# Layer 1: destination indices loaded as one row, converted on ScalarE and spread over the partitions by a TensorE product; PSUM banks reassigned

A Trainium2 kernel in raw Bass, reviewed for correctness before it was run.

## The reference

~~~python
import numpy as np
import jax
import jax.numpy as jnp
def _softmax(x, axis=-1):
    return jax.nn.softmax(x, axis=axis)
def _gelu(x):
    return jax.nn.gelu(x, approximate=True)
def _silu(x):
    return jax.nn.silu(x)
def _sigmoid(x):
    return jax.nn.sigmoid(x)
def _layernorm(x, axis=-1, eps=1e-05):
    m = jnp.mean(x, axis=axis, keepdims=True)
    v = jnp.var(x, axis=axis, keepdims=True)
    return (x - m) / jnp.sqrt(v + eps)
def _scatter_add(tgt, idx, src, axis=0):
    return tgt.at[idx].add(src)
def _segment_sum(src, seg, n):
    return jax.ops.segment_sum(src, seg, n)
kernel_name = 'mk_gnn_resnorm_d2_gnn_r8_3ecc0a'
def setup_inputs(seed: int=0):
    np.random.seed(seed)
    _w = jnp.asarray
    def _rec_inputs():
        import jax
        import jax.numpy as jnp
        _gk = jax.random.key(seed)
        x = -0.000202 + 1 * jax.random.normal(jax.random.fold_in(_gk, 1), (6250, 128), jnp.float32)
        _s = jax.random.randint(jax.random.fold_in(_gk, 2), (100000,), 0, 6250, jnp.int32)
        _d = jax.random.randint(jax.random.fold_in(_gk, 3), (100000,), 0, 6250, jnp.int32)
        _loop = jnp.arange(6250, dtype=jnp.int32)
        src = jnp.concatenate([_s, _d, _loop])
        dst = jnp.concatenate([_d, _s, _loop])
        _o = jnp.argsort(dst, stable=True)
        src = src[_o]
        dst = dst[_o]
        edge_attr_128 = -4.21973e-05 + 0.999841 * jax.random.normal(jax.random.fold_in(_gk, 11), (206250, 128), jnp.float32)
        edge_attr_16 = 0.000196303 + 1.00016 * jax.random.normal(jax.random.fold_in(_gk, 12), (206250, 16), jnp.float32)
        edge_weight1 = jax.random.uniform(jax.random.fold_in(_gk, 14), (206250, 1), jnp.float32, 0.0, 0.999999)
        return (x, src, dst, edge_attr_128, edge_attr_16, edge_weight1)
    x, src, dst, edge_attr_128, edge_attr_16, edge_weight1 = _rec_inputs()
    def _L0_gnn_setup():
        import jax, jax.numpy as jnp
        import numpy as np
        H, C = (4, 32)
        NEG_SLOPE = 0.2
        LN_EPS = 1e-05
        N_NODES = 6250
        N_EDGES = 200000
        IN_CH = 128
        EDGE_DIM = 16
        key = jax.random.key(seed)
        ks = jax.random.split(key, 10)
        sc = 0.1
        return {'x': jax.random.normal(ks[0], (N_NODES, IN_CH), jnp.float32), 'edge_index': jax.random.randint(ks[1], (2, N_EDGES), 0, N_NODES, jnp.int32), 'edge_attr': jax.random.normal(ks[2], (N_EDGES, EDGE_DIM), jnp.float32), 'W_lin': jax.random.normal(ks[3], (H * C, IN_CH), jnp.float32) * sc, 'W_edge': jax.random.normal(ks[4], (H * C, EDGE_DIM), jnp.float32) * sc, 'att_src': jax.random.normal(ks[5], (1, H, C), jnp.float32) * sc, 'att_dst': jax.random.normal(ks[6], (1, H, C), jnp.float32) * sc, 'att_edge': jax.random.normal(ks[7], (1, H, C), jnp.float32) * sc, 'bias': jnp.zeros((H * C,), jnp.float32), 'ln_gamma': jnp.ones((H * C,), jnp.float32), 'ln_beta': jnp.zeros((H * C,), jnp.float32)}
    _L0_gnn_all = _L0_gnn_setup()
    _L0_gnn_in = {k: v for k, v in _L0_gnn_all.items() if k in ('W_lin', 'W_edge', 'att_src', 'att_dst', 'att_edge', 'bias', 'ln_gamma', 'ln_beta')}
    del _L0_gnn_all
    def _L1_gnn_setup():
        import jax, jax.numpy as jnp
        import numpy as np
        N_NODES = 6250
        N_EDGES = 75000
        HIDDEN = 128
        N_HEADS = 8
        HEAD_DIM = HIDDEN // N_HEADS
        key = jax.random.key(seed)
        ks = jax.random.split(key, 7)
        x = jax.random.normal(ks[0], (N_NODES, HIDDEN), dtype=jnp.float32)
        w_ij = jax.random.normal(ks[1], (N_EDGES, HIDDEN), dtype=jnp.float32)
        edge_index = jax.random.randint(ks[2], (2, N_EDGES), 0, N_NODES, dtype=jnp.int64)
        cutoff = jax.random.uniform(ks[3], (N_EDGES, 1), dtype=jnp.float32)
        scale = 1.0 / np.sqrt(HIDDEN)
        Wq = jax.random.normal(ks[4], (HIDDEN, HIDDEN), dtype=jnp.float32) * scale
        Wk = jax.random.normal(ks[5], (HIDDEN, HIDDEN), dtype=jnp.float32) * scale
        Wv = jax.random.normal(ks[6], (HIDDEN, HIDDEN), dtype=jnp.float32) * scale
        return {'x': x, 'w_ij': w_ij, 'edge_index': edge_index, 'cutoff': cutoff, 'Wq': Wq, 'Wk': Wk, 'Wv': Wv}
    _L1_gnn_all = _L1_gnn_setup()
    _L1_gnn_in = {k: v for k, v in _L1_gnn_all.items() if k in ('Wq', 'Wk', 'Wv')}
    del _L1_gnn_all
    return {'x': x, 'src': src, 'dst': dst, 'edge_attr_128': edge_attr_128, 'edge_attr_16': edge_attr_16, 'edge_weight1': edge_weight1, 'L0_gnn_W_lin': _L0_gnn_in['W_lin'], 'L0_gnn_W_edge': _L0_gnn_in['W_edge'], 'L0_gnn_att_src': _L0_gnn_in['att_src'], 'L0_gnn_att_dst': _L0_gnn_in['att_dst'], 'L0_gnn_att_edge': _L0_gnn_in['att_edge'], 'L0_gnn_bias': _L0_gnn_in['bias'], 'L0_gnn_ln_gamma': _L0_gnn_in['ln_gamma'], 'L0_gnn_ln_beta': _L0_gnn_in['ln_beta'], 'L1_gnn_Wq': _L1_gnn_in['Wq'], 'L1_gnn_Wk': _L1_gnn_in['Wk'], 'L1_gnn_Wv': _L1_gnn_in['Wv']}
def reference(x, src, dst, edge_attr_128, edge_attr_16, edge_weight1, L0_gnn_W_lin, L0_gnn_W_edge, L0_gnn_att_src, L0_gnn_att_dst, L0_gnn_att_edge, L0_gnn_bias, L0_gnn_ln_gamma, L0_gnn_ln_beta, L1_gnn_Wq, L1_gnn_Wk, L1_gnn_Wv):
    import jax
    import jax.numpy as jnp
    def _L0_gnn_ref(x, edge_index, edge_attr, W_lin, W_edge, att_src, att_dst, att_edge, bias, ln_gamma, ln_beta):
        import jax, jax.numpy as jnp
        import numpy as np
        H, C = (4, 32)
        NEG_SLOPE = 0.2
        LN_EPS = 1e-05
        N_NODES = 6250
        N_EDGES = 200000
        IN_CH = 128
        EDGE_DIM = 16
        N = x.shape[0]
        src, dst = (edge_index[0], edge_index[1])
        xl = (x @ W_lin.T).reshape(N, H, C)
        ef = (edge_attr @ W_edge.T).reshape(-1, H, C)
        x_j = xl[src]
        x_i = xl[dst]
        alpha = (x_i * att_src).sum(-1) + (x_j * att_dst).sum(-1) + (ef * att_edge).sum(-1)
        alpha = jax.nn.leaky_relu(alpha, NEG_SLOPE)
        amax = jax.ops.segment_max(alpha, dst, num_segments=N)
        e = jnp.exp(alpha - amax[dst])
        denom = jax.ops.segment_sum(e, dst, num_segments=N)
        alpha = e / (denom[dst] + 1e-16)
        msg = x_j * alpha[..., None]
        out = jax.ops.segment_sum(msg, dst, num_segments=N)
        out = out.reshape(N, H * C) + bias
        out = out + x
        mu = out.mean(-1, keepdims=True)
        var = ((out - mu) ** 2).mean(-1, keepdims=True)
        out = (out - mu) / jnp.sqrt(var + LN_EPS) * ln_gamma + ln_beta
        return jax.nn.elu(out)
    def _L1_gnn_ref(x, w_ij, edge_index, cutoff, Wq, Wk, Wv):
        import jax, jax.numpy as jnp
        import numpy as np
        N_NODES = 6250
        N_EDGES = 75000
        HIDDEN = 128
        N_HEADS = 8
        HEAD_DIM = HIDDEN // N_HEADS
        n = x.shape[0]
        q = (x @ Wq.T).reshape(n, N_HEADS, HEAD_DIM)
        k = (x @ Wk.T).reshape(n, N_HEADS, HEAD_DIM)
        v = (x @ Wv.T).reshape(n, N_HEADS, HEAD_DIM)
        src = edge_index[0]
        dst = edge_index[1]
        q_i = q[dst]
        k_j = k[src]
        v_j = v[src]
        w = w_ij.reshape(-1, N_HEADS, HEAD_DIM)
        alpha = jnp.sum(q_i * w * k_j, axis=-1) / jnp.sqrt(jnp.float32(HEAD_DIM))
        alpha = alpha * cutoff
        msgs = alpha[..., None] * v_j
        out = jax.ops.segment_sum(msgs, dst, num_segments=n)
        return out.reshape(n, HIDDEN)
    edge_index = jnp.stack([src, dst])
    x = _layernorm(x + _L0_gnn_ref(x, edge_index, edge_attr_16, L0_gnn_W_lin, L0_gnn_W_edge, L0_gnn_att_src, L0_gnn_att_dst, L0_gnn_att_edge, L0_gnn_bias, L0_gnn_ln_gamma, L0_gnn_ln_beta), axis=-1)
    x = _layernorm(x + _L1_gnn_ref(x, edge_attr_128, edge_index, edge_weight1, L1_gnn_Wq, L1_gnn_Wk, L1_gnn_Wv), axis=-1)
    return x
_drawn_inputs = setup_inputs
def setup_inputs(seed=0):
    import zlib
    import numpy as np
    out = dict(_drawn_inputs(seed))
    spreads = {'L0_gnn_bias': (0.0, 0.1), 'L0_gnn_ln_gamma': (1.0, 0.2), 'L0_gnn_ln_beta': (0.0, 0.1)}
    factors = {}
    for name, (base, spread) in spreads.items():
        noise = np.random.default_rng([zlib.crc32(name.encode()), seed]).standard_normal(out[name].shape)
        drawn = base * np.exp(spread * noise) if base else spread * noise
        out[name] = jnp.asarray(drawn.astype(out[name].dtype))
    for name, factor in factors.items():
        out[name] = (out[name] * factor).astype(out[name].dtype)
    return out
~~~

## The kernel before

This version passed the check below.

Parts that the change does not touch are left out, as marked.

~~~python
import numpy as np
import concourse.bass as bass
from concourse import mybir
F32 = mybir.dt.float32
BF16 = mybir.dt.bfloat16
I32 = mybir.dt.int32
ALU = mybir.AluOpType
ACT = mybir.ActivationFunctionType
AX = mybir.AxisListType
P = 128
NODES, FEAT = 6250, 128
EDGES = 206250
HEADS0, HEADS1 = 4, 8
EDGE_DIM = 16
GROUP = 8
CHUNK_GROUPS = 12
CHUNK_TILES = GROUP * CHUNK_GROUPS
RUNS = P // HEADS0
RUN = CHUNK_TILES * P // RUNS
RUN_TILES = RUN // P
TILES = -(-EDGES // P)
CHUNKS = -(-TILES // CHUNK_TILES)
# ... lines 23 to 25 left out
LAST_TILES = TILES - (CHUNKS - 1) * CHUNK_TILES
LAST_GROUPS = -(-LAST_TILES // GROUP)
NODE_BLOCKS = -(-(NODES + P) // P)
NODE_ROWS = NODE_BLOCKS * P
MROW = FEAT + HEADS0
XROW = MROW + HEADS0
PARTS = 3
WIN = 42
KWIN = PARTS * WIN
PASS_MUL, PASS_SHIFT = 25, 10
MAX_PASSES = (NODES * PASS_MUL >> PASS_SHIFT) + 1
BATCH = 5
BATCHES = NODE_BLOCKS // BATCH
RING_COLS = 2 * CHUNK_TILES * XROW
LN_EPS = 1e-5
SLOPE = 0.2
NEG = -1e30
assert KWIN <= P and PASS_MUL * WIN >= 1 << PASS_SHIFT and GROUP * EDGE_DIM == P and CHUNKS % 2 == 1 and BATCHES % 2 == 0
assert RUN_TILES * RUNS == CHUNK_TILES and LAST_GROUPS % 2 == 0
def counter(eng, name):
    reg = eng.alloc_register(name)
    eng.reg_mov(reg, 0)
# ... lines 48 to 59 left out
def program(nc, xT, xpad, src_idx0, src_tile, dst_tile, dst_row, dst_runs, base_rep, last_rep, base_row,
            ea_turned, ea, ew, w_linT, w_lin, att, w_edge, att_edge, wqkvT, rows, ident, iota, node_of, own_tile, sel, sel_heads, fold,
            out):
    S = nc.alloc_semaphore
    def sb(name, shape, dt=F32):
        return nc.alloc_sbuf_tensor(name, shape, dt).ap()
    x_table = nc.dram_tensor("x_table", [NODE_ROWS, XROW], F32, kind="Internal").ap()
    ai_table = nc.dram_tensor("ai_table", [NODE_ROWS, PARTS, HEADS0], BF16, kind="Internal").ap()
    q_table = nc.dram_tensor("q_table", [NODE_ROWS, PARTS, FEAT], BF16, kind="Internal").ap()
    kv_table = nc.dram_tensor("kv_table", [NODE_ROWS, 2 * FEAT], F32, kind="Internal").ap()
# ... lines 70 to 91 left out
    psum = nc.alloc_psum_tensor("psum", [P, 8 * 512], F32).ap()
# ... lines 93 to 112 left out
    AI = NODE_BLOCKS * HEADS0
# ... lines 114 to 129 left out
    PIECE_PAIRS = 5
    PIECES = NODE_BLOCKS // (2 * PIECE_PAIRS)
    PIECE_NODES = 2 * PIECE_PAIRS * P
    LOADS = ((0, 1), (1, 3), (3, PIECES))
    assert PIECES * PIECE_NODES == NODE_ROWS and at + 4 * AI <= RING_COLS
    pair_ps = [psum[:, (2 + j) * 512:(2 + j) * 512 + 2 * W0] for j in range(PIECE_PAIRS)]
    with nc.Block() as block:
# ... lines 137 to 165 left out
        def _(pe):
            pe.wait_ge(weights_in, 96)
            pe.matmul(bank[0][:, 0:2 * HEADS0], w_lin_sb, att_sb, start=True, stop=True)
            pe.matmul(bank[1][:, 0:HEADS0], w_edge_sb, att_edge_sb, start=True, stop=True).then_inc(folded, 1)
            pe.wait_ge(folded_sb, 1)
            def piece(i):
# ... lines 172 to 183 left out
        def _(act):
            act.sem_inc(rows_copied, PIECE_PAIRS)
            for i in range(PIECES):
                for j in range(PIECE_PAIRS):
# ... lines 188 to 190 left out
                    act.activation(pair[:, :, 0:FEAT], made[:, :, 0:FEAT], ACT.Copy)
                    act.activation(pair[:, :, MROW:XROW], made[:, :, FEAT:FEAT + HEADS0], ACT.Copy).then_inc(rows_copied, 1)
        @block.vector
        def _(dve):
# ... lines 195 to 197 left out
            dve.wait_ge(folded, 1)
            dve.tensor_copy(rhs0[:, FEAT:W0], bank[0][:, 0:2 * HEADS0]).then_inc(folded_sb, 1)
            dve.tensor_tensor(out=we_att.rearrange("p (t h) -> p t h", h=HEADS0),
                              in0=bank[1][:, 0:HEADS0].unsqueeze(1).to_broadcast([P, GROUP, HEADS0]),
# ... lines 202 to 244 left out
def layer0(nc, S, sb, shared):
    k = shared
    GP = GROUP * P
# ... lines 248 to 255 left out
    ROWS = CHUNK_GROUPS * HEADS0
# ... lines 257 to 313 left out
    HALF = CHUNK_GROUPS // 2
    STEPS = 5
    run_ends = [ahead[:, RUN - 1:RUN], cols[:, 0:1], cols[:, 1:2]]
    with nc.Block() as block:
        @block.sync
        def _(sp):
# ... lines 320 to 322 left out
            with sp.Fori(0, CHUNKS) as s:
# ... lines 324 to 332 left out
                with sp.Fori(0, passes) as r:
                    with sp.Fori(0, HALF) as g:
# ... lines 335 to 337 left out
                        for u in range(2):
                            sp.wait_ge(dst_used, 2 * v + u + 1)
                            sp.dma_start(dst_all[u], k["dst_row"][0:1, bass.DynSlice((first_group + u) * GP, GP)]
                                         .to_broadcast([P, GP])).then_inc(dst_in[u], 16)
                            sp.wait_ge(scores_added, 2 * v + u + 1)
                            sp.dma_start(ai_win[:, bass.DynSlice((2 * g + u) * (ROWS + HEADS0), HEADS0)],
# ... lines 344 to 347 left out
        def _(pool):
            ALL = 16 * CHUNK_TILES
# ... lines 350 to 364 left out
            PAIRS = CHUNKS // 2 - 1
# ... lines 366 to 373 left out
        def _(pe):
# ... lines 375 to 387 left out
            def scores_group(d, g):
                pe.wait_ge(onehotT_made, d * CHUNK_GROUPS + g + 1)
                pe.wait_ge(ai_in[g % 2], 16 * (d * HALF + g // 2 + 1))
                for half in range(2):
# ... lines 392 to 394 left out
            def close_scores(s):
                for half in range(2):
                    last = pe.matmul(dst_ps[:, half * 512:(half + 1) * 512], zeros[:, 0:ROWS], zeros, start=False, stop=True)
                last.then_inc(scores_summed, 1)
                wait_here(pe, dst_copied, s + 1, pe_gate)
                for t in range(GROUP):
                    last = pe.transpose(dst_turned[:, t * ROWS:(t + 1) * ROWS], dst_scores[:, t * P:(t + 1) * P],
# ... lines 402 to 425 left out
            def sums_group(c, g):
                u = g % 2
                pe.wait_ge(msg_made, c + g + 1)
                for t in range(GROUP):
                    last = pe.matmul(rows_ps[u], onehot[u][:, t, :], message[u][:, t, :], start=t == 0, stop=t == GROUP - 1)
# ... lines 431 to 445 left out
            with pe.Fori(0, CHUNKS - 1) as s:
                maxima(s)
                open_scores(s + 1)
                with pe.Fori(0, passes) as r:
# ... lines 450 to 455 left out
                    pe.reg_add(d_visit, d_visit, 1)
                wait_here(pe, sums_added, pe.snap(c_visit), pe_gate)
                close_scores(s + 1)
            maxima(CHUNKS - 1)
# ... lines 460 to 468 left out
        def _(act):
            def copy_dst_scores(s):
                act.wait_ge(scores_summed, s + 1)
                act.activation(dst_scores, dst_ps, ACT.Copy).then_inc(dst_copied, 1)
            def exponentials(s):
                act.wait_ge(shifted, s + 1)
# ... lines 475 to 477 left out
                turned = runs_ps.rearrange("p (t q) -> p q t", t=RUN_TILES)
                act.activation(ex_ps.rearrange("p h (c t) -> p (h c) t", t=RUN_TILES), turned, ACT.Copy).then_inc(ex_copied, 1)
            def copy_sums(groups):
                with act.Fori(0, passes) as r:
                    c = act.snap(c_visit)
                    for g in range(groups):
                        act.wait_ge(rows_summed, c + g + 1)
                        act.wait_ge(summed, c + g + 1)
                        act.activation(sum_rows[g % 2], rows_ps[g % 2], ACT.Copy).then_inc(sum_rows_copied, 1)
                    act.reg_add(c_visit, c_visit, groups)
            passes = act.value_load(k["passes_sb"][0:1, 0:1], min_val=1, max_val=MAX_PASSES)
# ... lines 489 to 497 left out
        def _(dve):
# ... lines 499 to 520 left out
            def scores_onehot(u, v, group):
                dve.wait_ge(dst_in[u], 16 * (v + 1))
                dve.wait_ge(scores_added, 2 * v + u + 1)
                dve.tensor_scalar(onehotT[u], dst_all[u][0:KWIN, :], k["base_f"][0:KWIN, bass.DynSlice(group, 1)],
                                  k["node_pass"][0:KWIN, :], ALU.subtract, ALU.is_equal).then_inc(onehotT_made, 1)
                dve.drain().then_inc(dst_used, 1)
            def maxima(s):
# ... lines 528 to 602 left out
            def make(u, s, tile):
# ... lines 604 to 606 left out
                dve.tensor_tensor(
# ... lines 608 to 611 left out
                    .to_broadcast([P, GROUP, MROW // HEADS0, HEADS0]),
                    op=ALU.mult).then_inc(msg_made, 1)
            def add(u, start, group):
                dve.wait_ge(summed, group + 3)
                for sums, part in ((k["sumT"], sum_ps[u]), (k["denT"], den_ps[u])):
                    window = sums[:, bass.DynSlice(start, WIN)]
                    last = dve.tensor_tensor(out=window, in0=window, in1=part, op=ALU.add)
                last.then_inc(sums_added, 1)
            def messages(s, groups, more):
                first_pass()
                with dve.Fori(0, passes) as r:
                    def pair(g, first):
                        v = dve.snap(c_visit)
                        d = dve.snap(d_visit)
                        tile = 2 * g * GROUP
                        make(0, s, tile)
                        if more:
                            scores_onehot(0, d, (s + 1) * CHUNK_GROUPS + 2 * g)
                        else:
                            dve.drain()
                        if not first:
                            add(1, dve.snap(before, min_val=0, max_val=NODES), 2 * v - 1)
                        make(1, s, tile + GROUP)
                        if more:
# ... lines 636 to 640 left out
                        add(0, starts[0], 2 * v)
                        dve.reg_add(c_visit, c_visit, 1)
                        if more:
                            dve.reg_add(d_visit, d_visit, 1)
                    pair(0, True)
                    with dve.Fori(1, groups // 2) as g:
                        pair(g, False)
                    dve.drain()
                    add(1, dve.snap(before, min_val=0, max_val=NODES), 2 * dve.snap(c_visit) - 1)
                    next_pass()
                dve.drain().then_inc(rows_released, 1)
            first_pass()
            with dve.Fori(0, passes) as r:
                with dve.Fori(0, HALF) as g:
                    v = dve.snap(d_visit)
                    for u in range(2):
                        scores_onehot(u, v, 2 * g + u)
                    dve.reg_add(d_visit, d_visit, 1)
                next_pass()
            with dve.Fori(0, CHUNKS - 1) as s:
                maxima(s)
                messages(s, CHUNK_GROUPS, True)
            maxima(CHUNKS - 1)
            messages(CHUNKS - 1, LAST_GROUPS, False)
def between(nc, S, sb, shared):
    k = shared
    B = BATCH * FEAT
    DEN = HEADS0
# ... lines 669 to 672 left out
    rows_sb = part(3 * FEAT)
    bias, gamma, beta = (rows_sb[:, i * FEAT:(i + 1) * FEAT].unsqueeze(1).to_broadcast([P, BATCH, FEAT])
                         for i in range(3))
    w_sb = part(3 * FEAT)
# ... lines 677 to 691 left out
    x1 = k["x1_rows"]
    turned_ps = [k["psum"][:, 2 * 512:4 * 512], k["wide"][0]]
    y_ps = [t[:, 0:B] for t in turned_ps]
    dn_ps = [t[:, B:B + BATCH * HEADS0] for t in turned_ps]
    x1T_ps = k["wide"][1][:, 0:B]
    w_in = S("w_in")
    xb_in = [S(f"xb_in{i}") for i in range(2)]
# ... lines 699 to 721 left out
    with nc.Block() as block:
# ... lines 723 to 748 left out
        def _(pool):
# ... lines 750 to 757 left out
            def take_one_off(u, nth):
                pool.wait_ge(xb_in[u], 16 * (nth + 1))
                pool.tensor_tensor(out=x_in[u], in0=x_in[u], in1=minus_one.to_broadcast([P, B]), op=ALU.add)\
                    .then_inc(one_off, 1)
            def first_power(n):
# ... lines 763 to 803 left out
        def _(pe):
            def turn_sums(u, n):
# ... lines 806 to 809 left out
                for b in range(BATCH):
                    last = pe.matmul(dn_ps[u][:, b * HEADS0:(b + 1) * HEADS0], dT[u][:, b * P:(b + 1) * P],
                                     k["fold_sb"], start=True, stop=True)
                last.then_inc(sums_turned, 1)
            def turn_x1(u, n):
# ... lines 815 to 818 left out
            def products(u, n):
                pe.wait_ge(x1T_copied, n + 1)
                for b in range(BATCH):
                    pe.wait_ge(qkv_copied, BATCH * n + b + 1)
                    pe.matmul(k["bank"][b % 2 if u == 0 else (b + 1) % 2][:, 0:3 * FEAT], x1T[u][:, b * P:(b + 1) * P],
                              w_sb, start=True, stop=True).then_inc(qkv_made, 1)
            for u in range(2):
                turn_sums(u, u)
# ... lines 827 to 842 left out
        def _(act):
            def copy_sums(u, n):
                nodes = bass.DynSlice(n * B, B)
                act.activation(sT[u], k["sumT"][:, nodes], ACT.Copy)
                act.activation(dT[u], k["denT"][:, nodes], ACT.Copy).then_inc(sums_copied, 1)
            def exponentials(u, n):
                act.wait_ge(affine_made, n + 1)
                act.wait_ge(x_used, n + 1)
                act.activation(exp_y, y[u], ACT.Exp).then_inc(exp_made, 1)
            def batch(u, n, ahead):
# ... lines 853 to 863 left out
                act.wait_ge(x1_turned, n + 1)
                act.activation(x1T[u], x1T_ps, ACT.Copy).then_inc(x1T_copied, 1)
                act.activation(x1[:, bass.DynSlice(n * B, B)], x1s[u], ACT.Copy)
            def tables(u, n, times_written):
                if times_written is not None:
                    act.wait_ge(qkv_out[u], 16 * times_written)
                    act.wait_ge(q_split, n - 1)
                for b in range(BATCH):
                    act.wait_ge(qkv_made, BATCH * n + b + 1)
                    act.activation(qkv[u][:, b, :], k["bank"][b % 2 if u == 0 else (b + 1) % 2][:, 0:3 * FEAT],
                                   ACT.Copy).then_inc(qkv_copied, 1)
                act.drain()
                nodes = bass.DynSlice(n * BATCH * P, BATCH * P)
# ... lines 877 to 898 left out
        def _(dve):
# ... lines 900 to 903 left out
            def first_sums(u, n):
# ... lines 905 to 909 left out
                dve.tensor_tensor(out=y[u].rearrange("p (b h d) -> p b h d", b=BATCH, h=HEADS0),
                                  in0=y_ps[u].rearrange("p (b d h) -> p b h d", b=BATCH, h=HEADS0),
                                  in1=rden.rearrange("p (b h) -> p b h", h=HEADS0).unsqueeze(3)
                                  .to_broadcast([P, BATCH, HEADS0, FEAT // HEADS0]),
                                  op=ALU.mult).then_inc(sums_used, 1)
                dve.drain()
# ... lines 916 to 935 left out
                   .then_inc(x_used, 1)
                dve.drain()
                dve.scalar_tensor_tensor(out=y_second[u], in0=y[u], scalar=0.0, in1=y_second[u], op0=ALU.max, op1=ALU.add)
                dve.drain()
                spread(dve, blocks(y_second[u]), stats[1], mv[1], rstd[1 + u])
                dve.tensor_scalar(less[u], mv[1][:, :, 0], -1.0, None, ALU.mult).then_inc(less_made, 1)
            first_sums(0, 0)
            first_norm(0, 0)
            with dve.Fori(0, BATCHES // 2 - 1) as i:
                for u in range(2):
                    n = 2 * i + u
                    first_sums(1 - u, n + 1)
                    second_sums(u, n, i)
                    first_norm(1 - u, n + 1)
            first_sums(1, BATCHES - 1)
            second_sums(0, BATCHES - 2, BATCHES // 2 - 1)
            first_norm(1, BATCHES - 1)
            second_sums(1, BATCHES - 1, BATCHES // 2 - 1)
def spread(dve, y, stats, mv, rstd):
    for b in range(BATCH):
        dve.bn_stats(stats[:, b, :], y[:, b, :])
    dve.drain()
    for b in range(BATCH):
        dve.bn_aggr(mv[:, b, :], stats[:, b, :])
    dve.drain()
    return dve.tensor_scalar(rstd, mv[:, :, 1], LN_EPS, None, ALU.add)
def layer1(nc, S, sb, shared):
    k = shared
    GP = GROUP * P
    SLOTS = 4
    cut = [0]
    def part(cols):
        cut[0] += cols
        return k["ring"][:, cut[0] - cols:cut[0]]
    tiles3 = lambda t: t.rearrange("p (t n) -> p t n", t=GROUP)
    kv = [tiles3(part(2 * GP)) for _ in range(SLOTS)]
    w = [tiles3(part(GP)) for _ in range(SLOTS)]
    q_win = [part(FEAT // 2).bitcast(BF16)[0:KWIN, :] for _ in range(SLOTS)]
    prod = tiles3(part(GP))
    iota_pass = k["bank"][1][:, 0:WIN]
    message = [tiles3(part(GP)) for _ in range(2)]
    idx = k["idx1"]
    alpha = k["bank"][1][:, P:P + GROUP * HEADS1]
    edge_w = part(GROUPS1 * GROUP)
    assert cut[0] <= RING_COLS - NODE_ROWS
    GW = GROUP * WIN
    onehot = [tiles3(k["work"][:, u * GW:(u + 1) * GW]) for u in range(SLOTS)]
    onehotT = [k["work"][:, SLOTS * GW + u * GP // 2:SLOTS * GW + (u + 1) * GP // 2].bitcast(BF16)[0:KWIN, :] for u in range(2)]
    dst_all = k["dst_all"]
    sum_ps = [k["wide"][0][:, u * 512:u * 512 + WIN] for u in range(2)]
    q_ps = [k["psum"][:, 2 * 512:4 * 512], k["wide"][1]]
    edge_w_in = S("edge_w_in")
    idx_in = S("idx1_in")
    TURNS = 3
    kv_in = [[S(f"kv_in{i}_{c}") for c in range(TURNS)] for i in range(SLOTS)]
    w_in = [S(f"w1_in{i}") for i in range(SLOTS)]
    q_in = [S(f"q_in{i}") for i in range(SLOTS)]
    kv_ready = S("kv_ready")
    dst_in = [S(f"dst1_in{i}") for i in range(2)]
    onehotT_made = S("onehot1T_made")
    q_spread = S("q_spread")
    q_used = S("q_used")
    msg_made = S("msg1_made")
    summed = S("summed1")
    added = S("added1")
    pool_gate = S("pool1_gate")
    sp_gate = S("sp1_gate")
    ROUNDS = -(-GROUPS1 // SLOTS)
    LAST_ROUND = GROUPS1 - (ROUNDS - 1) * SLOTS
    assert LAST_ROUND == 2 and ROUNDS > 2
    def counters(eng, name):
        return [counter(eng, f"{name}_{what}1") for what in ("groups", "rounds", "full_rounds")]
    def values(eng, counts):
        groups, rounds, full = (eng.snap(reg) for reg in counts)
        return groups, [rounds if j < LAST_ROUND else full for j in range(SLOTS)]
    def count_round(eng, counts, groups):
        eng.reg_add(counts[0], counts[0], groups)
        eng.reg_add(counts[1], counts[1], 1)
        if groups == SLOTS:
            eng.reg_add(counts[2], counts[2], 1)
    with nc.Block() as block:
        @block.sync
        def _(sp):
            passes = sp.value_load(k["passes_sb"][0:1, 0:1], min_val=1, max_val=MAX_PASSES)
            counts = counters(sp, "sp")
            regs = [sp.alloc_register(f"sp_base1{u}") for u in range(SLOTS)]
            def one_round(i, groups, r):
                n0, _ = values(sp, counts)
                starts = window_starts(sp, regs, k["base_sb"], SLOTS * i, r)
                for j in range(groups):
                    sp.wait_ge(onehotT_made, n0 + j + 1)
                    sp.dma_start(dst_all[j % 2], k["dst_row"][0:1, bass.DynSlice((SLOTS * i + j) * GP, GP)]
                                 .to_broadcast([P, GP])).then_inc(dst_in[j % 2], 16)
                    sp.wait_ge(msg_made, n0 + j + 1)
                    sp.dma_start(q_win[j], k["q_table"][bass.DynSlice(starts[j], WIN), :, :].rearrange("n s f -> (n s) f"))\
                      .then_inc(q_in[j], 16)
                    sp.dma_start(w[j].rearrange("p t f -> p (t f)"), k["ea"][bass.DynSlice(SLOTS * i + j, 1), :, :]
                                 .rearrange("o p n -> (o p) n")).then_inc(w_in[j], 16)
                count_round(sp, counts, groups)
            sp.dma_start(idx, k["src_tile"]).then_inc(idx_in, 16)
            with sp.Fori(0, passes) as r:
                wait_here(sp, msg_made, values(sp, counts)[0] + SLOTS, sp_gate)
                with sp.Fori(0, ROUNDS - 1) as i:
                    one_round(i, SLOTS, r)
                one_round(ROUNDS - 1, LAST_ROUND, r)
        @block.gpsimd
        def _(pool):
            passes = pool.value_load(k["passes_sb"][0:1, 0:1], min_val=1, max_val=MAX_PASSES)
            counts = counters(pool, "pool")
            LAG = 3
            def one_round(i, r):
                n0 = values(pool, counts)[0]
                groups = SLOTS if i < ROUNDS - 1 else LAST_ROUND
                for j in range(groups):
                    wait_here(pool, msg_made, n0 + j + 1, pool_gate)
                    for t in range(GROUP):
                        tile = (SLOTS * i + j) * GROUP + t
                        pool.indirect_dma_start(kv[j][:, t, :], None, k["kv_table"],
                                                bass.IndirectOffsetOnAxis(idx[:, tile:tile + 1], 0))\
                            .then_inc(kv_in[j][i % TURNS], 16)
                        if t == LAG and j:
                            arrived(i, j - 1, r)
                        elif t == LAG and i:
                            arrived(i - 1, SLOTS - 1, r)
                count_round(pool, counts, groups)
            def arrived(i, j, r):
                in_a_pass = -(-(ROUNDS - (j >= LAST_ROUND) - i % TURNS) // TURNS)
                times = r * in_a_pass + (i // TURNS + 1)
                wait_here(pool, kv_in[j][i % TURNS], times * (16 * GROUP), pool_gate)
                pool.sem_inc(kv_ready, 1)
            pool.wait_ge(idx_in, 16)
            with pool.Fori(0, passes) as r:
                wait_here(pool, msg_made, values(pool, counts)[0] + SLOTS, pool_gate)
                for i in range(ROUNDS):
                    one_round(i, r)
                arrived(ROUNDS - 1, LAST_ROUND - 1, r)
        @block.tensor
        def _(pe):
            passes = pe.value_load(k["passes_sb"][0:1, 0:1], min_val=1, max_val=MAX_PASSES)
            counts = counters(pe, "pe")
            def spread(n, j, nth):
                pe.wait_ge(onehotT_made, n + 3)
                pe.wait_ge(q_in[j], 16 * (nth + 1))
                pe.wait_ge(q_used, n + 1)
                for t in range(GROUP):
                    last = pe.matmul(q_ps[j % 2][:, t * P:(t + 1) * P], onehotT[j % 2][:, t * P:(t + 1) * P], q_win[j],
                                     start=True, stop=True)
                last.then_inc(q_spread, 1)
            def sums(n, j):
                pe.wait_ge(msg_made, n + SLOTS + 1)
                pe.wait_ge(added, n + 1)
                for t in range(GROUP):
                    last = pe.matmul(sum_ps[j % 2], message[j % 2][:, t, :], onehot[j][:, t, :],
                                     start=t == 0, stop=t == GROUP - 1)
                last.then_inc(summed, 1)
            def one_round(groups):
                n0, uses = values(pe, counts)
                for j in range(groups):
                    if groups == SLOTS:
                        ahead = (j + 2) % SLOTS
                        spread(n0 + j + 2, ahead, uses[ahead] if j < 2 else uses[ahead] + 1)
                    sums(n0 + j, j)
                count_round(pe, counts, groups)
            with pe.Fori(0, passes) as r:
                n0, uses = values(pe, counts)
                for j in range(2):
                    spread(n0 + j, j, uses[j])
                with pe.Fori(0, ROUNDS - 1) as i:
                    one_round(SLOTS)
                one_round(LAST_ROUND)
        @block.scalar
        def _(act):
            act.wait_ge(idx_in, 16)
            act.dma_start(edge_w, k["ew"]).then_inc(edge_w_in, 16)
        @block.vector
        def _(dve):
            passes = dve.value_load(k["passes_sb"][0:1, 0:1], min_val=1, max_val=MAX_PASSES)
            counts = counters(dve, "dve")
            regs = [dve.alloc_register(f"dve_base1{u}") for u in range(SLOTS)]
            before = dve.alloc_register("dve_base_before1")
            for credit, n in ((onehotT_made, 2), (q_spread, 2), (q_used, 2), (msg_made, SLOTS), (added, 2)):
                dve.sem_inc(credit, n)
            dve.memset(k["sumT"], 0.0)
            dve.tensor_copy(iota_pass, k["iota_sb"])
            dve.tensor_copy(k["node_pass"], k["node_col"])
            dve.drain()
            dve.wait_ge(edge_w_in, 16)
            def make_onehot(i, n, j):
                dve.wait_ge(dst_in[j % 2], 8 * n + 16 - 8 * (j % 2))
                dve.wait_ge(q_spread, n + 1)
                dve.tensor_scalar(onehotT[j % 2], dst_all[j % 2][0:KWIN, :], k["base_f"][0:KWIN, bass.DynSlice(i, 1)],
                                  k["node_pass"][0:KWIN, :], ALU.subtract, ALU.is_equal).then_inc(onehotT_made, 1)
                dve.tensor_tensor(out=onehot[j], in0=iota_pass.unsqueeze(1).to_broadcast([P, GROUP, WIN]),
                                  in1=k["drel"][:, bass.DynSlice(i * GROUP, GROUP)].unsqueeze(2)
                                  .to_broadcast([P, GROUP, WIN]), op=ALU.is_equal)
            def messages(i, n, j, nth):
                dve.wait_ge(kv_ready, n + 1)
                dve.wait_ge(q_spread, n + 3)
                q = tiles3(q_ps[j % 2])
                dve.tensor_tensor(out=q, in0=q, in1=kv[j][:, :, 0:FEAT], op=ALU.mult)
                dve.drain()
                dve.wait_ge(w_in[j], 16 * (nth + 1))
                dve.tensor_tensor(out=prod, in0=q, in1=w[j], op=ALU.mult).then_inc(q_used, 1)
                dve.drain()
                dve.tensor_reduce(out=alpha, in_=prod.rearrange("p t (h d) -> p (t h) d", h=HEADS1),
                                  axis=AX.X, op=ALU.add)
                dve.drain()
                by_tile = alpha.rearrange("p (t h) -> p t h", h=HEADS1)
                dve.scalar_tensor_tensor(
                    out=by_tile, in0=by_tile, scalar=(FEAT // HEADS1) ** -0.5,
                    in1=edge_w[:, bass.DynSlice(i * GROUP, GROUP)].unsqueeze(2).to_broadcast([P, GROUP, HEADS1]),
                    op0=ALU.mult, op1=ALU.mult)
                dve.drain()
                dve.tensor_tensor(
                    out=message[j % 2].rearrange("p t (h d) -> p t h d", h=HEADS1),
                    in0=kv[j][:, :, FEAT:].rearrange("p t (h d) -> p t h d", h=HEADS1),
                    in1=by_tile.unsqueeze(3).to_broadcast([P, GROUP, HEADS1, FEAT // HEADS1]),
                    op=ALU.mult).then_inc(msg_made, 1)
            def add(n, j, start):
                dve.wait_ge(summed, n + 1)
                window = k["sumT"][:, bass.DynSlice(start, WIN)]
                dve.tensor_tensor(out=window, in0=window, in1=sum_ps[j % 2], op=ALU.add).then_inc(added, 1)
            def one_round(i, groups, first, r):
                n0, uses = values(dve, counts)
                starts = window_starts(dve, regs, k["base_sb"], SLOTS * i, r)
                for j in range(groups):
                    if groups == SLOTS:
                        make_onehot(SLOTS * i + j + 2, n0 + j + 2, (j + 2) % SLOTS)
                    messages(SLOTS * i + j, n0 + j, j, uses[j])
                    if j:
                        add(n0 + j - 1, j - 1, starts[j - 1])
                    elif not first:
                        add(n0 - 1, SLOTS - 1, dve.snap(before, min_val=0, max_val=NODES))
                dve.reg_mov(before, starts[groups - 1])
                count_round(dve, counts, groups)
            with dve.Fori(0, passes) as r:
                n0 = values(dve, counts)[0]
                for j in range(2):
                    make_onehot(j, n0 + j, j)
                one_round(0, SLOTS, True, r)
                with dve.Fori(1, ROUNDS - 1) as i:
                    one_round(i, SLOTS, False, r)
                one_round(ROUNDS - 1, LAST_ROUND, False, r)
                dve.drain()
                add(values(dve, counts)[0] - 1, LAST_ROUND - 1, dve.snap(before, min_val=0, max_val=NODES))
                dve.drain()
                for numbers in (k["node_pass"], iota_pass):
                    dve.tensor_scalar(numbers, numbers, float(WIN), None, ALU.add)
                dve.drain()
def final(nc, S, sb, shared):
    k = shared
    B = BATCH * FEAT
    blocks = lambda t: t.rearrange("p (b f) -> p b f", b=BATCH)
    sT = [k["ring"][:, u * B:(u + 1) * B] for u in range(2)]
    y = [k["ring"][:, (2 + u) * B:(3 + u) * B] for u in range(2)]
    o = [k["ring"][:, (4 + u) * B:(5 + u) * B] for u in range(2)]
    at = 6 * B
    stats, mv, less, rstd, shift = ([k["ring"][:, at + (2 * c + u) * 32:][:, 0:width] for u in range(2)]
                                    for c, width in enumerate((6 * BATCH, 2 * BATCH, BATCH, BATCH, BATCH)))
    half_neg = k["ring"][:, at + 320:at + 320 + BATCH]
    x1 = k["x1_rows"]
    copied = S("copied2")
    turned = S("turned2")
    added = S("added2")
    var_made = S("var2_made")
    rstd_made = S("rstd2_made")
    made = S("made2")
    written = [S(f"written{i}") for i in range(2)]
    with nc.Block() as block:
        @block.scalar
        def _(act):
            def copy(u, n):
                act.activation(sT[u], k["sumT"][:, bass.DynSlice(n * B, B)], ACT.Copy).then_inc(copied, 1)
            def batch(u, n, times_written, more):
                if more:
                    act.wait_ge(turned, n + 1)
                    copy(u, n + 2)
                act.wait_ge(rstd_made, n + 1)
                if times_written is not None:
                    act.wait_ge(written[u], 16 * times_written)
                for b in range(BATCH):
# ... lines 1217 to 1221 left out
            for u in range(2):
                batch(u, u, None, True)
            with act.Fori(1, BATCHES // 2 - 1) as i:
                for u in range(2):
                    batch(u, 2 * i + u, i, True)
            for u in range(2):
                batch(u, BATCHES - 2 + u, BATCHES // 2 - 1, False)
        @block.gpsimd
        def _(pool):
# ... lines 1231 to 1239 left out
        def _(pe):
            with pe.Fori(0, BATCHES // 2) as i:
                for u in range(2):
                    pe.wait_ge(copied, 2 * i + u + 1)
                    pe.wait_ge(added, 2 * i + u + 1)
                    for b in range(BATCH):
                        last = pe.transpose(k["wide"][u][:, b * P:(b + 1) * P], sT[u][:, b * P:(b + 1) * P], k["ident_sb"])
                    last.then_inc(turned, 1)
        @block.vector
        def _(dve):
            dve.sem_inc(added, 2)
            dve.sem_inc(made, 2)
            with dve.Fori(0, BATCHES // 2) as i:
                for u in range(2):
                    n = 2 * i + u
                    dve.wait_ge(turned, n + 1)
                    dve.wait_ge(made, n + 1)
                    dve.tensor_tensor(out=y[u], in0=k["wide"][u][:, 0:B], in1=x1[:, bass.DynSlice(n * B, B)], op=ALU.add)\
                       .then_inc(added, 1)
                    dve.drain()
                    means = blocks(mv[u])
# ... lines 1261 to 1272 left out
def kernel(x, src, dst, edge_attr_128, edge_attr_16, edge_weight1, L0_gnn_W_lin, L0_gnn_W_edge,
# ... lines 1274 to 1282 left out
    dst_p = np.concatenate([dst, np.full(slots - EDGES, NODES, i32)])
    slots1 = GROUPS1 * GROUP * P
    ea = np.concatenate([np.asarray(edge_attr_128), np.zeros((slots1 - EDGES, FEAT), f32)])
    ea16 = np.concatenate([np.asarray(edge_attr_16), np.zeros((slots - EDGES, EDGE_DIM), f32)])
# ... lines 1287 to 1291 left out
    dst_runs = np.tile(runs.reshape(CHUNKS, 1, RUNS, RUN + 2), (1, HEADS0, 1, 1)).reshape(CHUNKS, P, RUN + 2)
# ... lines 1293 to 1301 left out
    arrays = {
        "xT": xpad.T, "xpad": xpad,
        "src_idx0": src_p.reshape(CHUNKS, CHUNK_TILES, P).transpose(0, 2, 1),
        "src_tile": src_p[:slots1].reshape(GROUPS1 * GROUP, P).T,
        "dst_tile": dst_p.reshape(TILES0, P).T,
        "dst_runs": dst_runs,
        "base_rep": np.broadcast_to(group_ends[:, 0], (P, GROUPS0)),
        "last_rep": np.broadcast_to(group_ends[:, -1], (P, GROUPS0)),
        "base_row": group_ends[:, 0].reshape(1, GROUPS0),
        "dst_row": dst_p.reshape(1, -1),
        "ea_turned": ea16.reshape(GROUPS0, GROUP, P, EDGE_DIM).transpose(0, 1, 3, 2).reshape(GROUPS0, P, P),
        "ea": ea.reshape(GROUPS1, GROUP, P, FEAT).transpose(0, 2, 1, 3).reshape(GROUPS1, P, GROUP * FEAT), "ew": ew.reshape(GROUPS1 * GROUP, P).T,
        "w_linT": np.asarray(L0_gnn_W_lin).T[:, np.arange(FEAT).reshape(HEADS0, -1).T.ravel()], "w_lin": np.asarray(L0_gnn_W_lin),
        "att": np.concatenate([by_head(L0_gnn_att_dst), by_head(L0_gnn_att_src)], axis=1),
        "w_edge": np.tile(np.asarray(L0_gnn_W_edge), (1, GROUP)), "att_edge": by_head(L0_gnn_att_edge),
# ... lines 1317 to 1321 left out
        "own_tile": np.kron(np.eye(GROUP, dtype=f32), np.ones((EDGE_DIM, HEADS0), f32)),
        "iota": np.broadcast_to(np.arange(WIN, dtype=f32), (P, WIN)),
        "sel": np.tile(sel4, (1, FEAT // HEADS0)),
        "fold": np.eye(HEADS0, dtype=f32),
        "sel_heads": sel4,
    }
    arrays = {name: np.ascontiguousarray(a) for name, a in arrays.items()}
    nc = bacc.Bacc("TRN2", target_bir_lowering=False, num_devices=1)
    args = {name: nc.dram_tensor(f"{name}_dram", list(a.shape), mybir.dt.from_np(a.dtype), kind="ExternalInput").ap()
            for name, a in arrays.items()}
    args["out"] = nc.dram_tensor("out_dram", [NODE_ROWS, FEAT], F32, kind="ExternalOutput").ap()
# ... lines 1333 to 1336 left out
~~~

## The change

Layer 1 used to fetch each group's destination indices with a DMA that broadcast one row of DRAM to 128 partitions. The new version loads the row once, turns it into fp32 on ScalarE, and multiplies it by a row of ones on TensorE so that it appears on all `KWIN` partitions of PSUM, where VectorE compares it to make `onehotT`. To free two banks for the spread row, the window sums become a single buffer in bank 1, and `iota_pass` and `alpha` move to bank 0. TensorE runs the spread three groups ahead of the sums, so the extra step stays off the critical path.

~~~diff
--- before.py
+++ after.py
@@ -971,19 +971,22 @@
     kv = [tiles3(part(2 * GP)) for _ in range(SLOTS)]
     w = [tiles3(part(GP)) for _ in range(SLOTS)]
     q_win = [part(FEAT // 2).bitcast(BF16)[0:KWIN, :] for _ in range(SLOTS)]
     prod = tiles3(part(GP))
-    iota_pass = k["bank"][1][:, 0:WIN]
+    iota_pass = k["bank"][0][:, 0:WIN]
     message = [tiles3(part(GP)) for _ in range(2)]
     idx = k["idx1"]
-    alpha = k["bank"][1][:, P:P + GROUP * HEADS1]
+    alpha = k["bank"][0][:, P:P + GROUP * HEADS1]
     edge_w = part(GROUPS1 * GROUP)
     assert cut[0] <= RING_COLS - NODE_ROWS
     GW = GROUP * WIN
     onehot = [tiles3(k["work"][:, u * GW:(u + 1) * GW]) for u in range(SLOTS)]
     onehotT = [k["work"][:, SLOTS * GW + u * GP // 2:SLOTS * GW + (u + 1) * GP // 2].bitcast(BF16)[0:KWIN, :] for u in range(2)]
-    dst_all = k["dst_all"]
-    sum_ps = [k["wide"][0][:, u * 512:u * 512 + WIN] for u in range(2)]
+    dst_row = [k["dst_all"][u][0:1, :] for u in range(2)]
+    dst_f = [k["dst_all"][u][32:33, :].bitcast(F32) for u in range(2)]
+    dst_ps = k["wide"][0][0:KWIN, :]
+    ones = part(KWIN)[32:33, :]
+    sum_ps = k["bank"][1][:, 0:WIN]
     q_ps = [k["psum"][:, 2 * 512:4 * 512], k["wide"][1]]
     edge_w_in = S("edge_w_in")
     idx_in = S("idx1_in")
     TURNS = 3
@@ -991,8 +994,10 @@
     w_in = [S(f"w1_in{i}") for i in range(SLOTS)]
     q_in = [S(f"q_in{i}") for i in range(SLOTS)]
     kv_ready = S("kv_ready")
     dst_in = [S(f"dst1_in{i}") for i in range(2)]
+    dst_copied = S("dst1_copied")
+    dst_spread = S("dst1_spread")
     onehotT_made = S("onehot1T_made")
     q_spread = S("q_spread")
     q_used = S("q_used")
     msg_made = S("msg1_made")
@@ -1022,11 +1027,11 @@
             def one_round(i, groups, r):
                 n0, _ = values(sp, counts)
                 starts = window_starts(sp, regs, k["base_sb"], SLOTS * i, r)
                 for j in range(groups):
-                    sp.wait_ge(onehotT_made, n0 + j + 1)
-                    sp.dma_start(dst_all[j % 2], k["dst_row"][0:1, bass.DynSlice((SLOTS * i + j) * GP, GP)]
-                                 .to_broadcast([P, GP])).then_inc(dst_in[j % 2], 16)
+                    sp.wait_ge(dst_copied, n0 + j + 1)
+                    sp.dma_start(dst_row[j % 2], k["dst_row"][0:1, bass.DynSlice((SLOTS * i + j) * GP, GP)])\
+                      .then_inc(dst_in[j % 2], 16)
                     sp.wait_ge(msg_made, n0 + j + 1)
                     sp.dma_start(q_win[j], k["q_table"][bass.DynSlice(starts[j], WIN), :, :].rearrange("n s f -> (n s) f"))\
                       .then_inc(q_in[j], 16)
                     sp.dma_start(w[j].rearrange("p t f -> p (t f)"), k["ea"][bass.DynSlice(SLOTS * i + j, 1), :, :]
@@ -1072,8 +1077,15 @@
         @block.tensor
         def _(pe):
             passes = pe.value_load(k["passes_sb"][0:1, 0:1], min_val=1, max_val=MAX_PASSES)
             counts = counters(pe, "pe")
+            def spread_dst(n, j):
+                pe.wait_ge(dst_copied, n + 3)
+                pe.wait_ge(onehotT_made, n + 2)
+                for half in range(2):
+                    last = pe.matmul(dst_ps[:, half * 512:(half + 1) * 512], ones, dst_f[j % 2][:, half * 512:(half + 1) * 512],
+                                     start=True, stop=True)
+                last.then_inc(dst_spread, 1)
             def spread(n, j, nth):
                 pe.wait_ge(onehotT_made, n + 3)
                 pe.wait_ge(q_in[j], 16 * (nth + 1))
                 pe.wait_ge(q_used, n + 1)
@@ -1084,47 +1096,64 @@
             def sums(n, j):
                 pe.wait_ge(msg_made, n + SLOTS + 1)
                 pe.wait_ge(added, n + 1)
                 for t in range(GROUP):
-                    last = pe.matmul(sum_ps[j % 2], message[j % 2][:, t, :], onehot[j][:, t, :],
+                    last = pe.matmul(sum_ps, message[j % 2][:, t, :], onehot[j][:, t, :],
                                      start=t == 0, stop=t == GROUP - 1)
                 last.then_inc(summed, 1)
-            def one_round(groups):
+            def one_round(groups, last=False):
                 n0, uses = values(pe, counts)
                 for j in range(groups):
                     if groups == SLOTS:
                         ahead = (j + 2) % SLOTS
                         spread(n0 + j + 2, ahead, uses[ahead] if j < 2 else uses[ahead] + 1)
+                        if not last or j < LAST_ROUND - 1:
+                            spread_dst(n0 + j + 3, j + 3)
                     sums(n0 + j, j)
                 count_round(pe, counts, groups)
             with pe.Fori(0, passes) as r:
                 n0, uses = values(pe, counts)
                 for j in range(2):
+                    spread_dst(n0 + j, j)
                     spread(n0 + j, j, uses[j])
-                with pe.Fori(0, ROUNDS - 1) as i:
+                spread_dst(n0 + 2, 2)
+                with pe.Fori(0, ROUNDS - 2) as i:
                     one_round(SLOTS)
+                one_round(SLOTS, True)
                 one_round(LAST_ROUND)
         @block.scalar
         def _(act):
             act.wait_ge(idx_in, 16)
             act.dma_start(edge_w, k["ew"]).then_inc(edge_w_in, 16)
+            passes = act.value_load(k["passes_sb"][0:1, 0:1], min_val=1, max_val=MAX_PASSES)
+            pair = counter(act, "act_pair1")
+            with act.Fori(0, passes) as r:
+                with act.Fori(0, GROUPS1 // 2) as i:
+                    n = act.snap(pair)
+                    for u in range(2):
+                        act.wait_ge(dst_in[u], 16 * (n + 1))
+                        act.wait_ge(dst_spread, 2 * n + u + 1)
+                        act.activation(dst_f[u], dst_row[u], ACT.Copy).then_inc(dst_copied, 1)
+                    act.reg_add(pair, pair, 1)
         @block.vector
         def _(dve):
             passes = dve.value_load(k["passes_sb"][0:1, 0:1], min_val=1, max_val=MAX_PASSES)
             counts = counters(dve, "dve")
             regs = [dve.alloc_register(f"dve_base1{u}") for u in range(SLOTS)]
             before = dve.alloc_register("dve_base_before1")
-            for credit, n in ((onehotT_made, 2), (q_spread, 2), (q_used, 2), (msg_made, SLOTS), (added, 2)):
+            for credit, n in ((onehotT_made, 2), (dst_copied, 2), (dst_spread, 2), (q_spread, 2), (q_used, 2),
+                              (msg_made, SLOTS), (added, 1)):
                 dve.sem_inc(credit, n)
             dve.memset(k["sumT"], 0.0)
+            dve.memset(ones, 1.0)
             dve.tensor_copy(iota_pass, k["iota_sb"])
             dve.tensor_copy(k["node_pass"], k["node_col"])
             dve.drain()
             dve.wait_ge(edge_w_in, 16)
             def make_onehot(i, n, j):
-                dve.wait_ge(dst_in[j % 2], 8 * n + 16 - 8 * (j % 2))
+                dve.wait_ge(dst_spread, n + 3)
                 dve.wait_ge(q_spread, n + 1)
-                dve.tensor_scalar(onehotT[j % 2], dst_all[j % 2][0:KWIN, :], k["base_f"][0:KWIN, bass.DynSlice(i, 1)],
+                dve.tensor_scalar(onehotT[j % 2], dst_ps, k["base_f"][0:KWIN, bass.DynSlice(i, 1)],
                                   k["node_pass"][0:KWIN, :], ALU.subtract, ALU.is_equal).then_inc(onehotT_made, 1)
                 dve.tensor_tensor(out=onehot[j], in0=iota_pass.unsqueeze(1).to_broadcast([P, GROUP, WIN]),
                                   in1=k["drel"][:, bass.DynSlice(i * GROUP, GROUP)].unsqueeze(2)
                                   .to_broadcast([P, GROUP, WIN]), op=ALU.is_equal)
@@ -1153,9 +1182,9 @@
                     op=ALU.mult).then_inc(msg_made, 1)
             def add(n, j, start):
                 dve.wait_ge(summed, n + 1)
                 window = k["sumT"][:, bass.DynSlice(start, WIN)]
-                dve.tensor_tensor(out=window, in0=window, in1=sum_ps[j % 2], op=ALU.add).then_inc(added, 1)
+                dve.tensor_tensor(out=window, in0=window, in1=sum_ps, op=ALU.add).then_inc(added, 1)
             def one_round(i, groups, first, r):
                 n0, uses = values(dve, counts)
                 starts = window_starts(dve, regs, k["base_sb"], SLOTS * i, r)
                 for j in range(groups):
~~~

## The check

The check is the build for the chip, then a run in the instruction-level simulator with its race detector on. The run must end, and the outputs must be finite and agree with the reference within bounds. The ways it can end:

A. it passes
B. a data race: two accesses to the same memory (SBUF, PSUM or DRAM) that nothing orders, a PSUM bank conflict among them
C. a semaphore race: a wait that different increments can meet, or an increment or clear that is not ordered with a wait and can change what the wait sees
D. deadlock or hang: instructions wait on each other for ever, whether the build finds the cycle, the simulator stops, or the run times out
E. NaN or inf turns up in an output or on the way
F. wrong values: finite, but they differ from the reference by more than the check allows
G. a read of memory that was never written or still holds another tile's data, or an access out of bounds
H. the build refuses the kernel: no space, an operand or instruction that the hardware rules do not allow, or a check of the builder such as low-precision accumulation
I. the chip stops the program with an error

## The review, before the run

**`ones`: the least trusted place.** VectorE writes it with `dve.memset(ones, 1.0)`, and TensorE reads it as the stationary operand in `spread_dst`. All credits are given earlier in VectorE's program, in the loop ending `dve.sem_inc(credit, n)`.

Tracing the first `spread_dst(0, 0)`:
- It waits for `dst_copied >= 3` and `onehotT_made >= 2`.
- The second wait is met by the credit alone. The first needs the credit of 2 plus one ScalarE copy.
- That copy needs `dst_in[0] >= 16` and `dst_spread >= 1`, and the latter is credit again.
- SP's load needs `msg_made >= 4` and `dst_copied >= 1`, both credit.

No link in this chain follows the memset. The memset also sits behind `dve.memset(k["sumT"], 0.0)`, about 6400 fp32 columns or roughly 6.7 µs at one element per cycle. The load, copy and product take a similar time, so either order is possible. Later products are covered because `spread(0, ...)` waits for `onehotT_made >= 3`, which follows the drain. The first pair of products is not ordered with the write. The ring bytes hold older data, so this is a race and not a read of unwritten memory.

**Count of spreads over one pass.** `GROUPS1` = 202, `ROUNDS` = 51, `LAST_ROUND` = 2.
- The prologue spreads groups 0 to 2.
- `pe.Fori(0, ROUNDS - 2)` makes 49 rounds of four, covering groups 3 to 198.
- The last full round starts at 196 and must spread 199, 200 and 201, which is j = 0, 1, 2.
- The guard `j < LAST_ROUND - 1` admits only j = 0. The bound needed is `LAST_ROUND + 1`.

So 200 spreads are made and `dst_spread` stops at 202. `make_onehot` for group 200 waits for 203. VectorE stops there, and TensorE stops in `spread(200)` on `onehotT_made >= 203`. This is a certain hang at the end of the first pass, if the run gets that far. The race lies at the start of the same pass.

**Checked and sound:**
- `dst_row[u]`: SP's `dst_copied >= n + 1` means copy n-2 is done before the row is reloaded. Only one load per semaphore is in flight.
- `dst_f[u]`: ScalarE's `dst_spread >= 2n + u + 1` means the spread two groups back has read it.
- `dst_ps`: `onehotT_made >= n + 2` means group n-1 was compared before the overwrite. VectorE's `dst_spread >= n + 3` means group n has arrived.
- `sum_ps`, one buffer with credit 1: `added >= n + 1` means `add(n-1)` finished before `sums(n)` starts. `add` waits for `summed`.
- Banks: bank 0 is used by VectorE alone. Bank 1 alternates through `summed` and `added`. Banks 4 and 5, presumed to be `wide[0]`, alternate through `dst_spread` and `onehotT_made`.
- `onehot[j]` and `message`: `add(n-4)` precedes `make_onehot(n)`, and `add(n-2)` precedes `messages(n)`.
- Credits: ScalarE's first increment of `dst_copied` and TensorE's first of `dst_spread` both follow VectorE's credit through waits.
- Steady state: spreads, comparisons and sums form no cycle. ScalarE makes 101 pairs a pass, and 202 is even, so parity holds across passes.
- Space: `ones` ends at ring column 17358, below 19712, although the assert stands before it.
- Operands: `ones` and `dst_f` both start at partition 32, each product is 512 fp32 columns in one bank, and ScalarE moves partition 0 to 32, which is a quadrant start.
- Numerics: indices up to 6250 times 1.0 are exact in fp32, so `is_equal` still holds.

There are two faults. A detector that judges by ordering meets the unordered `ones` first, in the opening product of layer 1. If it does not report there, the run hangs 200 groups later.

Chances: A 1%, B 54%, C 2%, D 37%, E 1%, F 2%, G 1%, H 2%, I 0%.

Forecast: B

## The result

The version failed with a data race.

~~~text
RaceCondition: Single-core race (core 0)
READ(ring) without proper synchronization with prior op WRITE(ring) which is DVE instruction #2034, but this READ is only synchronized with DVE instructions through #2032.
Prior Instruction I-12220 : DVE Memset out=[dt.float32@ring_set+852816:[[26112, 1], [1, 126]]] mode=Const constant=1065353216 
Current Instruction I-11808 :  PE Matmult wait:S[onehot1T_made]>=R[PE_tmp_11805] out=[dt.float32@psum_set+2048:[[4096, 126], [1, 512]]] in=[dt.float32@dst_all0_set+32768:[[1024, 1], [1, 512]], dt.float32@ring_set+852816:[[26112, 1], [1, 126]]] start_tensor_calc=True stop_tensor_calc=True tile_size=(32, 128) tile_position=(32, 0) 
~~~

## The repair

A later version passed the same check. Against the failing version:

~~~diff
--- before.py
+++ after.py
@@ -1100,19 +1100,19 @@
                     last = pe.matmul(sum_ps, message[j % 2][:, t, :], onehot[j][:, t, :],
                                      start=t == 0, stop=t == GROUP - 1)
                 last.then_inc(summed, 1)
             def one_round(groups, last=False):
                 n0, uses = values(pe, counts)
                 for j in range(groups):
                     if groups == SLOTS:
                         ahead = (j + 2) % SLOTS
                         spread(n0 + j + 2, ahead, uses[ahead] if j < 2 else uses[ahead] + 1)
-                        if not last or j < LAST_ROUND - 1:
+                        if not last or j + 3 < SLOTS + LAST_ROUND:
                             spread_dst(n0 + j + 3, j + 3)
                     sums(n0 + j, j)
                 count_round(pe, counts, groups)
             with pe.Fori(0, passes) as r:
                 n0, uses = values(pe, counts)
                 for j in range(2):
                     spread_dst(n0 + j, j)
                     spread(n0 + j, j, uses[j])
                 spread_dst(n0 + 2, 2)
@@ -1134,23 +1134,24 @@
                         act.wait_ge(dst_spread, 2 * n + u + 1)
                         act.activation(dst_f[u], dst_row[u], ACT.Copy).then_inc(dst_copied, 1)
                     act.reg_add(pair, pair, 1)
         @block.vector
         def _(dve):
             passes = dve.value_load(k["passes_sb"][0:1, 0:1], min_val=1, max_val=MAX_PASSES)
             counts = counters(dve, "dve")
             regs = [dve.alloc_register(f"dve_base1{u}") for u in range(SLOTS)]
             before = dve.alloc_register("dve_base_before1")
+            dve.memset(ones, 1.0)
+            dve.drain()
             for credit, n in ((onehotT_made, 2), (dst_copied, 2), (dst_spread, 2), (q_spread, 2), (q_used, 2),
                               (msg_made, SLOTS), (added, 1)):
                 dve.sem_inc(credit, n)
             dve.memset(k["sumT"], 0.0)
-            dve.memset(ones, 1.0)
             dve.tensor_copy(iota_pass, k["iota_sb"])
             dve.tensor_copy(k["node_pass"], k["node_col"])
             dve.drain()
             dve.wait_ge(edge_w_in, 16)
             def make_onehot(i, n, j):
                 dve.wait_ge(dst_spread, n + 3)
                 dve.wait_ge(q_spread, n + 1)
                 dve.tensor_scalar(onehotT[j % 2], dst_ps, k["base_f"][0:KWIN, bass.DynSlice(i, 1)],
                                   k["node_pass"][0:KWIN, :], ALU.subtract, ALU.is_equal).then_inc(onehotT_made, 1)
~~~

## Which parts matter

Each of these was run through the same check:

- only the part of the repair at lines 1109 to 1109 (from `if not last or j < LAST_ROUND - 1:`) of the failing version: failed with a data race, as before
- only the part of the repair at lines 1143 to 1143 (from `for credit, n in ((onehotT_made, 2), (dst_copied, 2), (dst_spread, 2),`) of the failing version: failed with a data race, as before
- only the part of the repair at lines 1147 to 1147 (from `dve.memset(ones, 1.0)`) of the failing version: deadlocked ("DeadlockException: Deadlock detected! / simulate(): machine quiescent with 5 timeline(s) still parked — deadlock: /   core 0 I-12527: parked on SemWait { wait: SyncWait { sync_type: semaphore, id: 206, ant_name: Some("dst1_spread"), wait_mode: sem_ge_reg, wait_value: None, wait_reg: Some("DVE_tmp_12524") }, receive_overhead_ns: 11 }")
- the repair without its part at lines 1109 to 1109 (from `if not last or j < LAST_ROUND - 1:`) of the failing version: deadlocked ("DeadlockException: Deadlock detected! / simulate(): machine quiescent with 5 timeline(s) still parked — deadlock: /   core 0 I-12529: parked on SemWait { wait: SyncWait { sync_type: semaphore, id: 206, ant_name: Some("dst1_spread"), wait_mode: sem_ge_reg, wait_value: None, wait_reg: Some("DVE_tmp_12526") }, receive_overhead_ns: 11 }")
- the repair without its part at lines 1143 to 1143 (from `for credit, n in ((onehotT_made, 2), (dst_copied, 2), (dst_spread, 2),`) of the failing version: gave wrong values ("output 0 (6250, 128): relative error 1.184e+00 (under 2e-2 is asked for); farthest at (4209, 56): 3.1981325149536133 for -4.3259172439575195")
- the repair without its part at lines 1147 to 1147 (from `dve.memset(ones, 1.0)`) of the failing version: failed with a data race, as before

## Why

**The fault.** The change adds a constant, `ones`, which VectorE writes with `dve.memset(ones, 1.0)` and TensorE reads as the stationary operand in `spread_dst`. The memset stands after the loop that ends in `dve.sem_inc(credit, n)`, so every initial credit is given before `ones` is written.

The first product's waits need nothing later than those credits:
- `spread_dst(n0 + j, j)` for group 0 waits for `onehotT_made` at 2, which the credit meets.
- It waits for `dst_copied` at 3, which is the credit of 2 plus one ScalarE copy.
- That copy waits for `dst_in[0]` and for `dst_spread` at 1, the latter met by credit.
- SP's load of the row waits for `msg_made` and `dst_copied`, both met by credit.

No link in this chain follows the memset.

**The message.** It names a DVE Memset with constant 1065353216 (the bits of 1.0) on ring, 126 columns wide, and a PE Matmult that waits on `onehot1T_made`. The moving operand, `dst_all0_set+32768` with rows of 1024, is partition 32, column 0 of `dst_all[0]`. The output, `psum_set+2048`, is the start of bank 4. This is the first half of an even group's spread.

It must be group 0 of the first pass. Every later spread follows `spread(n0, 0)`, which waits for `onehotT_made` at 3, and that increment comes after VectorE's drain. TensorE was ordered only "through #2032", while the memset is #2034. The old constants in that prologue (`sumT`, `iota_pass`, `node_pass`) are read in this block by VectorE alone, so credits ahead of them did no harm.

**What the repair does.** It moves the memset, followed by `dve.drain()`, ahead of the credits. TensorE's direct wait on `onehotT_made` then already implies that `ones` is complete. This removes the cause, as far as the check shows.

The insertion and the removal are both needed:
- With only the insertion at 1143, or with the repair lacking the removal at 1147, the late memset remains and the race returns.
- With the late memset removed and none inserted, the race goes but `ones` is never set. With the guard repaired as well, that gave a relative error of 1.184.

A memset ahead of the credits without the drain was not run.

**The second fault.** The guard at 1109 has nothing to do with the race; repairing it alone leaves the race. It is a separate hang that the race hid.

The counts are 202 groups and 51 rounds. The last full round starts at group 196 and must spread 199, 200 and 201. `j < LAST_ROUND - 1` admits only j = 0, so 200 spreads plus a credit of 2 leave `dst_spread` at 202.

In that round at j = 2, VectorE's `make_onehot` for group 200 waits for 203. TensorE's `spread_dst` for group 200 belonged at j = 1 and is skipped. TensorE goes on to `spread` for group 200 at j = 2, which waits for `onehotT_made` at 203, the increment VectorE has not reached. Each waits for the other.

The two runs with the race gone and the old guard kept both deadlocked on `dst1_spread`. The new guard, `j + 3 < SLOTS + LAST_ROUND`, admits j = 0, 1 and 2.

**Not settled.** The message does not say which instruction #2032 is, nor whether the failing run had read wrong bytes when it stopped. The message calls the write the prior operation, so the simulator may well have had 1.0 there in time.

## On a chip

The race could do harm: the Trainium skill's overview says the engines run in parallel and meet only through semaphores, so TensorE could load stale ring bytes as `ones`, spread wrong indices for group 0 and give a wrong `onehotT`. Whether it would depends on timing that was not run: by the skill's rates `sumT`'s memset of 6400 columns alone takes about 6.7 µs, and the competing load and copy take a few microseconds. The skipped spreads would hang a chip too, because by the code's counts no increment ever comes for that wait.

## The review in hindsight

The forecast was right, and it named the very pair of instructions. The deciding step was to trace the first product's waits back to their sources and write "No link in this chain follows the memset." It also settled that "Later products are covered", which limits the race to the opening spread.

It found the second fault as well, with the right count: 200 spreads, `dst_spread` at 202, a wait for 203. It gave the bound as `LAST_ROUND + 1`, which equals the repair's condition. The choice between B and D rested on order in the program: the race lies at the start of the pass and the hang near its end. The runs of parts confirm that order, since the deadlock appears only once the late memset is gone.

## What to carry to other kernels

When a change adds a constant that one engine writes and another reads, look at where the write stands against the initial semaphore credits: a wait that credits alone can meet proves nothing about instructions after them. Write and drain such constants before the credits, and check that no credit can fire before the write has completed: the Trainium skill's PSUM page puts a standalone increment on the drain instruction itself. When a software pipeline gets a deeper lead, count the guarded calls of the last full round against the waits, since an early race can hide a hang behind it.
